# A change to a kernel

A Trainium2 kernel in raw Bass. Each change is traced through the code before it is run; then its result is given, and at the end why.

## The inputs

From the reference program:

~~~python
kernel_name = 'mk_adj_preln_d2_adj_r2_c9d73a'
~~~

The reference program's inputs, by name, type and shape:

~~~text
x: float32 [8, 1024, 384]
adj: float32 [8, 1024, 1024]
L0_gnn_Wq: float32 [384, 384]
L0_gnn_bq: float32 [384]
L0_gnn_Wk: float32 [384, 384]
L0_gnn_bk: float32 [384]
L0_gnn_Wv: float32 [384, 384]
L0_gnn_bv: float32 [384]
L0_gnn_beta: float32 []
L1_gnn_Wq: float32 [384, 384]
L1_gnn_Wk: float32 [384, 384]
L1_gnn_Wv: float32 [384, 384]
L1_gnn_bv: float32 [384]
L1_gnn_Wo: float32 [384, 384]
L1_gnn_bo: float32 [384]
~~~

## The kernel

This version passes the check below.

~~~python
from contextlib import ExitStack
import concourse.bass as bass
from concourse import mybir
F32 = mybir.dt.float32
F32R = mybir.dt.float32r
ALU = mybir.AluOpType
ACT = mybir.ActivationFunctionType
P = 128
B, N, D, H = 8, 1024, 384, 12
HD = D // H
NT = N // P
KD = D // P
HG = P // HD
HALF = 512
GROUPS = B * KD
CHUNK = 256
CHUNKS = N // CHUNK
QT = CHUNK // P
TILES = CHUNKS * HG * QT
CT = HG * QT
TRAIL = 4
LATE = 2
SLOTS = GROUPS * CHUNKS + LATE
EPS = 1e-5
MASKED = -9.0e15
BIG = 3.0e38
GONE = -1.0e30
TINY = 1.0e-30
class Scratch:
    def __init__(self, nc):
        self.q = nc.dram_tensor("q_parts", [GROUPS, 2, P, N], F32).ap()
        self.k = nc.dram_tensor("k_parts", [GROUPS, 2, P, N], F32).ap()
        self.v = nc.dram_tensor("v_rows", [GROUPS, P, NT * P], F32).ap()
        self.o = nc.dram_tensor("attended_t", [SLOTS, P, CHUNK], F32).ap()
        self.x1 = nc.dram_tensor("x_between", [B, N, D], F32).ap()
class Mem:
    def __init__(self, nc, ctx, tag):
        self.nc, self.ctx, self.tag = nc, ctx, tag
        self.holds = self.sem("holds")
    def hold(self, eng, sem, value):
        eng.wait_ge(sem, value)
        eng.sem_inc(self.holds, 1)
    def sb(self, name, shape, dt=F32):
        return self.ctx.enter_context(self.nc.sbuf_tensor(f"{name}_{self.tag}", shape, dt))
    def ps(self, name, shape):
        return self.ctx.enter_context(self.nc.psum_tensor(f"{name}_{self.tag}", shape, F32))
    def sem(self, name):
        return self.ctx.enter_context(self.nc.semaphore(f"{name}_{self.tag}"))
def project(nc, layer, x_in, ident_in, wq_in, wk_in, wv_in, bq_in, bk_in, bv_in, scratch):
    q_scale = float(HD) ** -0.5 if layer == 0 else float(D) ** -0.5
    UNITS = 2 * KD * 2
    with ExitStack() as ctx:
        m = Mem(nc, ctx, f"project{layer}")
        ident = m.sb("ident", [P, P])
        w = m.sb("w", [P, 3, KD, D])
        qk_bias = m.sb("qk_bias", [P, 2, KD])
        v_bias = m.sb("v_bias", [P, D])
        x = m.sb("x", [P, NT, D])
        att = m.sb("att", [P, KD * CHUNKS, CHUNK])
        h = m.sb("h", [P, NT, D])
        stats = m.sb("stats", [P, NT, 6])
        moments = m.sb("moments", [P, NT, 2])
        var = m.sb("var", [P, NT])
        std = m.sb("std", [P, NT])
        rstd = m.sb("rstd", [P, NT])
        h_t = m.sb("h_t", [P, KD, N])
        full = m.sb("full", [P, 2, HALF])
        high = m.sb("high", [P, 2, HALF], F32R)
        low = m.sb("low", [P, 2, HALF], F32R)
        v_out = m.sb("v_out", [P, 2, D])
        turn_ps = m.ps("turn_ps", [P, 2, HALF])
        att_ps = m.ps("att_ps", [P, 2, HALF])
        qk_ps = m.ps("qk_ps", [P, 2, HALF])
        v_ps = m.ps("v_ps", [P, 2, HALF])
        consts_in = m.sem("consts_in")
        x_loaded = m.sem("x_loaded")
        att_loaded = m.sem("att_loaded")
        x_free = m.sem("x_free")
        att_turned = m.sem("att_turned")
        x_added = m.sem("x_added")
        x1_stored = m.sem("x1_stored")
        stats_done = m.sem("stats_done")
        moments_done = m.sem("moments_done")
        var_ready = m.sem("var_ready")
        std_ready = m.sem("std_ready")
        rstd_ready = m.sem("rstd_ready")
        h_ready = m.sem("h_ready")
        h_turned = m.sem("h_turned")
        h_t_ready = m.sem("h_t_ready")
        qk_done = m.sem("qk_done")
        full_ready = m.sem("full_ready")
        high_ready = m.sem("high_ready")
        low_ready = m.sem("low_ready")
        qk_stored = [m.sem(f"qk_stored{i}") for i in range(2)]
        v_done = m.sem("v_done")
        v_ready = m.sem("v_ready")
        v_stored = [m.sem(f"v_stored{i}") for i in range(2)]
        N_CONSTS = 4 + (3 if layer == 0 else 1)
        block = ctx.enter_context(nc.Block())
        @block.sync
        def _(sp):
            for t, src in enumerate((wq_in, wk_in, wv_in)):
                sp.dma_start(w[:, t], src.rearrange("(c p) n -> p c n", p=P)).then_inc(consts_in, 16)
            sp.dma_start(ident[:], ident_in).then_inc(consts_in, 16)
            sp.dma_start(v_bias[:], bv_in.partition_broadcast(P)).then_inc(consts_in, 16)
            if layer == 0:
                sp.dma_start(qk_bias[:, 0, :], bq_in).then_inc(consts_in, 16)
                sp.dma_start(qk_bias[:, 1, :], bk_in).then_inc(consts_in, 16)
            with sp.Fori(0, B) as b:
                if layer == 1:
                    m.hold(sp, x_added, (b + 1) * NT)
                    sp.dma_start(scratch.x1[bass.ds(b, 1)].rearrange("a (t p) d -> p (a t) d", p=P), x[:]).then_inc(x1_stored, 16)
                for u in range(UNITS):
                    tensor, fg, half = u // (2 * KD), u // 2 % KD, u % 2
                    dst = (scratch.q, scratch.k)[tensor]
                    for part, tile, ready in ((0, high, high_ready), (1, low, low_ready)):
                        m.hold(sp, ready, b * UNITS + u + 1)
                        sp.dma_start(dst[bass.ds(b * KD + fg, 1), part, :, half * HALF:(half + 1) * HALF].rearrange("a p n -> (a p) n"),
                                     tile[:, u % 2].bitcast(F32)).then_inc(qk_stored[u % 2], 16)
                for t in range(NT):
                    m.hold(sp, v_ready, b * NT + t + 1)
                    sp.dma_start(scratch.v[bass.ds(b * KD, KD), :, t * P:(t + 1) * P].rearrange("g p f -> p g f"),
                                 v_out[:, t % 2].rearrange("p (g f) -> p g f", g=KD)).then_inc(v_stored[t % 2], 16)
            for i in range(2):
                sp.wait_ge(qk_stored[i], 32 * (UNITS // 2 * B + 1))
                sp.wait_ge(v_stored[i], 16 * (NT // 2 * B + 1))
            if layer == 1:
                sp.wait_ge(x1_stored, 16 * (B + 1))
        @block.gpsimd
        def _(pool):
            pool.nop().then_inc(x_free, NT)
            for i in range(2):
                pool.nop().then_inc(qk_stored[i], 32)
                pool.nop().then_inc(v_stored[i], 16)
            if layer == 1:
                pool.nop().then_inc(x1_stored, 16)
            with pool.Fori(0, B) as b:
                pool.wait_ge(x_free, NT * (b + 1))
                if layer == 1:
                    pool.wait_ge(x1_stored, 16 * (b + 1))
                pool.dma_start(x[:], x_in[bass.ds(b, 1)].rearrange("a (t p) d -> p (a t) d", p=P)).then_inc(x_loaded, 16)
                if layer == 1:
                    pool.dma_start(att[:], scratch.o[bass.ds(b * (KD * CHUNKS) + LATE, KD * CHUNKS)].rearrange("s p n -> p s n")).then_inc(att_loaded, 16)
        @block.scalar
        def _(act):
            with act.Fori(0, B) as b:
                act.wait_ge(var_ready, b + 1)
                nc.scalar.activation(std[:], var[:], ACT.Sqrt).then_inc(std_ready, 1)
                for t in range(NT):
                    act.wait_ge(h_turned, b * NT + t + 1)
                    nc.scalar.activation(h_t[:, :, t * P:(t + 1) * P], turn_ps[:, t % 2, 0:D].rearrange("p (c n) -> p c n", c=KD),
                                         ACT.Relu).then_inc(h_t_ready, 1)
                for u in range(UNITS):
                    act.wait_ge(full_ready, b * UNITS + u + 1)
                    act.wait_ge(qk_stored[u % 2], 32 * (b * (UNITS // 2) + u // 2 + 1))
                    nc.scalar.activation(high[:, u % 2], full[:, u % 2], ACT.Copy).then_inc(high_ready, 1)
        @block.vector
        def _(dve):
            dve.wait_ge(consts_in, 16 * N_CONSTS)
            with dve.Fori(0, B) as b:
                dve.wait_ge(x_loaded, 16 * (b + 1))
                if layer == 1:
                    for t in range(NT):
                        dve.wait_ge(att_turned, b * NT + t + 1)
                        nc.vector.tensor_tensor(x[:, t], x[:, t], att_ps[:, t % 2, 0:D], ALU.add).then_inc(x_added, 1)
                for t in range(NT):
                    if layer == 1:
                        dve.wait_ge(x_added, b * NT + t + 1)
                    nc.vector.bn_stats(stats[:, t], x[:, t]).then_inc(stats_done, 1)
                for t in range(NT):
                    m.hold(dve, stats_done, b * NT + t + 1)
                    nc.vector.bn_aggr(moments[:, t], stats[:, t]).then_inc(moments_done, 1)
                dve.wait_ge(moments_done, (b + 1) * NT)
                nc.vector.tensor_scalar(var[:], moments[:, :, 1], EPS, None, ALU.add).then_inc(var_ready, 1)
                dve.wait_ge(std_ready, b + 1)
                nc.vector.reciprocal(rstd[:], std[:]).then_inc(rstd_ready, 1)
                dve.wait_ge(rstd_ready, b + 1)
                for t in range(NT):
                    nc.vector.tensor_scalar(h[:, t], x[:, t], moments[:, t, 0:1], rstd[:, t:t + 1], ALU.subtract, ALU.mult).then_inc(h_ready, 1)
                dve.wait_ge(h_ready, (b + 1) * NT)
                dve.nop().then_inc(x_free, NT)
                for u in range(UNITS):
                    tensor, fg = u // (2 * KD), u // 2 % KD
                    dve.wait_ge(qk_done, b * UNITS + u + 1)
                    dve.wait_ge(qk_stored[u % 2], 32 * (b * (UNITS // 2) + u // 2 + 1))
                    bias = qk_bias[:, tensor, fg:fg + 1] if layer == 0 else 0.0
                    nc.vector.tensor_scalar(full[:, u % 2], qk_ps[:, u % 2], bias, 1.0 if tensor else q_scale,
                                            ALU.add, ALU.mult).then_inc(full_ready, 1)
                    dve.wait_ge(high_ready, b * UNITS + u + 1)
                    nc.vector.tensor_tensor(low[:, u % 2], full[:, u % 2], high[:, u % 2].bitcast(F32), ALU.subtract).then_inc(low_ready, 1)
                for t in range(NT):
                    dve.wait_ge(v_done, b * NT + t + 1)
                    dve.wait_ge(v_stored[t % 2], 16 * (b * (NT // 2) + t // 2 + 1))
                    nc.vector.tensor_tensor(v_out[:, t % 2], v_ps[:, t % 2, 0:D], v_bias[:], ALU.add).then_inc(v_ready, 1)
        @block.tensor
        def _(pe):
            pe.wait_ge(consts_in, 16 * N_CONSTS)
            with pe.Fori(0, B) as b:
                if layer == 1:
                    pe.wait_ge(att_loaded, 16 * (b + 1))
                    for t in range(NT):
                        if t >= 2:
                            pe.wait_ge(x_added, b * NT + t - 1)
                        for g in range(KD):
                            last = nc.tensor.transpose(att_ps[:, t % 2, g * P:(g + 1) * P],
                                                       att[:, g * CHUNKS + t // QT, (t % QT) * P:(t % QT + 1) * P], ident[:])
                        last.then_inc(att_turned, 1)
                for t in range(NT):
                    pe.wait_ge(h_ready, b * NT + t + 1)
                    if t >= 2:
                        pe.wait_ge(h_t_ready, b * NT + t - 1)
                    for c in range(KD):
                        last = nc.tensor.transpose(turn_ps[:, t % 2, c * P:(c + 1) * P], h[:, t, c * P:(c + 1) * P], ident[:])
                    last.then_inc(h_turned, 1)
                pe.wait_ge(h_t_ready, (b + 1) * NT)
                for u in range(UNITS):
                    tensor, fg, half = u // (2 * KD), u // 2 % KD, u % 2
                    if u >= 2:
                        pe.wait_ge(full_ready, b * UNITS + u - 1)
                    for c in range(KD):
                        last = nc.tensor.matmul(qk_ps[:, u % 2], w[:, tensor, c, fg * P:(fg + 1) * P],
                                                h_t[:, c, half * HALF:(half + 1) * HALF], start=(c == 0), stop=(c == KD - 1))
                    last.then_inc(qk_done, 1)
                for t in range(NT):
                    if t >= 2:
                        pe.wait_ge(v_ready, b * NT + t - 1)
                    for c in range(KD):
                        last = nc.tensor.matmul(v_ps[:, t % 2, 0:D], h_t[:, c, t * P:(t + 1) * P], w[:, 2, c, :],
                                                start=(c == 0), stop=(c == KD - 1))
                    last.then_inc(v_done, 1)
def attend(nc, layer, adj_in, ident_in, beta_in, scratch):
    with ExitStack() as ctx:
        m = Mem(nc, ctx, f"attend{layer}")
        ident = m.sb("ident", [P, P])
        ones = m.sb("ones", [P, HD])
        beta = m.sb("beta", [P, 1])
        q_st = m.sb("q_st", [P, HG, N], F32R)
        k_st = m.sb("k_st", [P, HG, N], F32R)
        v_now = m.sb("v_now", [P, NT, P])
        v_kept = m.sb("v_kept", [P, NT, P])
        bias = m.sb("bias", [P, NT, N])
        rows = m.sb("rows", [P, 4, N])
        neg_max = m.sb("neg_max", [P, TILES])
        if layer == 0:
            adj = m.sb("adj", [P, QT, N])
            masked = m.sb("masked", [P, N])
            shift = neg_max
        else:
            spare = m.sb("spare", [P, N])
            neg_min = m.sb("neg_min", [P, TILES])
            max_zero = m.sb("max_zero", [P, TILES])
            all_zero = m.sb("all_zero", [P, TILES])
            shift = m.sb("shift", [P, TILES])
        probs = m.sb("probs", [P, 2, HG, NT, CHUNK])
        pairs = m.sb("pairs", [P, 2, HG, NT // 2, CHUNK])
        sums_inv = m.sb("sums_inv", [P, 2, CHUNK])
        out_t = m.sb("out_t", [P, 2, CHUNK])
        s_ps = m.ps("s_ps", [P, 2, N])
        t_ps = m.ps("t_ps", [P, 2, HALF])
        o_ps = m.ps("o_ps", [P, 2, HALF])
        consts_in = m.sem("consts_in")
        inited = m.sem("inited")
        qk_loaded = [m.sem(f"qk_loaded{j}") for j in range(HG)]
        adj_loaded = [m.sem(f"adj_loaded{c}") for c in range(CHUNKS)]
        v_loaded = m.sem("v_loaded")
        v_copied = m.sem("v_copied")
        scored = m.sem("scored")
        negated = m.sem("negated")
        checked = m.sem("checked")
        max_zero_ready = m.sem("max_zero_ready")
        all_zero_ready = m.sem("all_zero_ready")
        shift_ready = m.sem("shift_ready") if layer else negated
        score_read = checked if layer else negated
        shifted_ready = m.sem("shifted_ready")
        turned = m.sem("turned")
        exp_done = m.sem("exp_done")
        paired = m.sem("paired")
        pv_done = m.sem("pv_done")
        masked_ready = m.sem("masked_ready")
        weighted = m.sem("weighted")
        bias_ready = m.sem("bias_ready")
        adj_used = m.sem("adj_used")
        sums_ready = m.sem("sums_ready")
        inv_ready = m.sem("inv_ready")
        out_ready = m.sem("out_ready")
        out_stored = [m.sem(f"out_stored{i}") for i in range(2)]
        QK_IN = 16 * 8
        block = ctx.enter_context(nc.Block())
        @block.sync
        def _(sp):
            def load_qk(r, j):
                heads = slice(j * HD, (j + 1) * HD)
                for row, part in enumerate((0, 0, 1, 1)):
                    sp.dma_start(q_st[row * HD:(row + 1) * HD, j].bitcast(F32),
                                 scratch.q[bass.ds(r, 1), part, heads, :].rearrange("a p n -> (a p) n")).then_inc(qk_loaded[j], 16)
                for row, part in enumerate((0, 1, 0, 1)):
                    sp.dma_start(k_st[row * HD:(row + 1) * HD, j].bitcast(F32),
                                 scratch.k[bass.ds(r, 1), part, heads, :].rearrange("a p n -> (a p) n")).then_inc(qk_loaded[j], 16)
            def load_adj(b, c):
                dst = adj[:] if layer == 0 else bias[:, c * QT:(c + 1) * QT]
                sp.dma_start(dst, adj_in[bass.ds(b, 1), c * CHUNK:(c + 1) * CHUNK, :].rearrange("a (t p) n -> p (a t) n", p=P)).then_inc(adj_loaded[c], 16)
            def load_v(r):
                sp.dma_start(v_now[:], scratch.v[bass.ds(r, 1)].rearrange("a p (t f) -> (a p) t f", t=NT)).then_inc(v_loaded, 16)
            def store(n, i):
                m.hold(sp, out_ready, n + 2)
                sp.dma_start(scratch.o[bass.ds(n, 1)].rearrange("a p n -> (a p) n"), out_t[:, i]).then_inc(out_stored[i], 16)
            def group(r, next_r, refill):
                for c in range(CHUNKS):
                    if c == CHUNKS - 1:
                        for j in range(HG // 2):
                            m.hold(sp, scored, r * TILES + c * CT + (j + 1) * QT)
                            load_qk(next_r, j)
                    store(r * CHUNKS + c, c % 2)
                    if c == CHUNKS - 1:
                        for j in range(HG // 2, HG):
                            m.hold(sp, scored, r * TILES + c * CT + (j + 1) * QT)
                            load_qk(next_r, j)
                    if refill is not None:
                        this_b, next_b = refill
                        if layer == 0:
                            m.hold(sp, adj_used, (this_b + 1) * CHUNKS + c)
                        else:
                            m.hold(sp, score_read, r * TILES + (c + 1) * CT + layer)
                        load_adj(next_b, c)
                m.hold(sp, pv_done, r * CHUNKS + CHUNKS - 2 + LATE + 1)
                m.hold(sp, v_copied, r + 2)
                load_v(next_r)
            sp.dma_start(ident[:], ident_in).then_inc(consts_in, 16)
            sp.dma_start(beta[:], beta_in.partition_broadcast(P)).then_inc(consts_in, 16)
            for c in range(CHUNKS):
                if c == 1:
                    for j in range(HG):
                        load_qk(0, j)
                    load_v(0)
                if layer == 0 and c:
                    m.hold(sp, adj_used, c)
                load_adj(0, c)
            with sp.Fori(0, B - 1) as b:
                with sp.Fori(0, KD - 1) as g:
                    group(b * KD + g, b * KD + g + 1, None)
                group(b * KD + KD - 1, b * KD + KD, (b, b + 1))
            for r in range(GROUPS - KD, GROUPS):
                group(r, min(r + 1, GROUPS - 1), (B - 1, B - 1) if r == GROUPS - 1 else None)
            for i in range(LATE):
                store(GROUPS * CHUNKS + i, i)
            for i in range(2):
                sp.wait_ge(out_stored[i], 16 * (SLOTS // 2 + 1))
            for j in range(HG):
                sp.wait_ge(qk_loaded[j], QK_IN * (GROUPS + 1))
            for c in range(CHUNKS):
                sp.wait_ge(adj_loaded[c], 16 * (B + 1))
            sp.wait_ge(v_loaded, 16 * (GROUPS + 1))
        @block.gpsimd
        def _(pool):
            nc.gpsimd.memset(probs[:, 0, :, 0], 1.0).then_inc(inited, 1)
            nc.gpsimd.memset(v_kept[:], 0.0).then_inc(inited, 1)
            nc.gpsimd.memset(ones[:], 1.0).then_inc(inited, 1)
            nc.gpsimd.memset(probs[:, 1], 1.0).then_inc(inited, 1)
            nc.gpsimd.memset(pairs[:], 2.0).then_inc(inited, 1)
            with pool.Fori(0, GROUPS) as r:
                for t in range(TILES):
                    m.hold(pool, shift_ready, r * TILES + t + 1)
                    nc.gpsimd.tensor_scalar(rows[:, t % 4], rows[:, t % 4], -1.0, shift[:, t:t + 1],
                                            ALU.mult, ALU.add).then_inc(shifted_ready, 1)
        @block.scalar
        def _(act):
            act.nop().then_inc(exp_done, 2 * TRAIL)
            for i in range(2):
                act.nop().then_inc(out_stored[i], 16)
            with act.Fori(0, GROUPS) as r:
                for t in range(TILES):
                    c, j, u = t // CT, t // QT % HG, t % QT
                    if t % CT == 0:
                        act.wait_ge(pv_done, r * CHUNKS + c - 2 + LATE + 1)
                    for half in range(2):
                        keys = slice(half * NT // 2, (half + 1) * NT // 2)
                        act.wait_ge(turned, (r * TILES + t) * 2 + half + 1)
                        nc.scalar.activation(probs[:, c % 2, j, keys, u * P:(u + 1) * P],
                                             t_ps[:, half].rearrange("p (k n) -> p k n", k=NT // 2), ACT.Exp).then_inc(exp_done, 1)
        @block.vector
        def _(dve):
            def make_bias(b, c):
                dve.wait_ge(adj_loaded[c], 16 * (b + 1))
                for u in range(QT):
                    n = (b * CHUNKS + c) * QT + u
                    dve.wait_ge(bias_ready, n + 1)
                    nc.vector.tensor_scalar(masked[:], adj[:, u], 0.0, MASKED, ALU.is_le, ALU.mult).then_inc(masked_ready, 1)
                    dve.wait_ge(masked_ready, n + 1)
                    nc.vector.tensor_scalar(adj[:, u], adj[:, u], 0.0, beta[:, 0:1], ALU.max, ALU.mult).then_inc(weighted, 1)
                    dve.wait_ge(weighted, n + 1)
                    nc.vector.tensor_tensor(bias[:, c * QT + u], adj[:, u], masked[:], ALU.add).then_inc(bias_ready, 1)
                dve.wait_ge(bias_ready, (b * CHUNKS + c + 1) * QT + 1)
                dve.nop().then_inc(adj_used, 1)
            def finish(n, n_half, i):
                dve.wait_ge(pv_done, n + 1)
                nc.vector.reciprocal(sums_inv[:, i], o_ps[:, i, CHUNK:]).then_inc(inv_ready, 1)
                dve.wait_ge(inv_ready, n + 1)
                dve.wait_ge(out_stored[i], 16 * (n_half + 1))
                nc.vector.tensor_tensor(out_t[:, i], o_ps[:, i, 0:CHUNK], sums_inv[:, i], ALU.mult).then_inc(out_ready, 1)
            def group(b, r, refill_b):
                for t in range(TILES):
                    c, qi = t // CT, t // CT * QT + t % QT
                    n = r * TILES + t
                    if layer == 1 and t % CT == 0:
                        dve.wait_ge(adj_loaded[c], 16 * (b + 1))
                    m.hold(dve, scored, n + 1)
                    nc.vector.tensor_tensor_reduce(out=rows[:, t % 4], in0=s_ps[:, t % 2], in1=bias[:, qi], scale=-1.0, scalar=BIG,
                                                   op0=ALU.add, op1=ALU.min, accum_out=neg_max[:, t:t + 1]).then_inc(negated, 1)
                    if layer == 1:
                        dve.wait_ge(negated, n + 1)
                        m.hold(dve, checked, n + 1)
                        nc.vector.tensor_tensor_reduce(out=spare[:], in0=s_ps[:, t % 2], in1=bias[:, qi], scale=-1.0, scalar=-BIG,
                                                       op0=ALU.add, op1=ALU.max, accum_out=neg_min[:, t:t + 1]).then_inc(checked, 1)
                        nc.vector.tensor_scalar(max_zero[:, t:t + 1], neg_max[:, t:t + 1], 0.0, GONE, ALU.is_equal, ALU.mult).then_inc(max_zero_ready, 1)
                        dve.wait_ge(checked, n + 2)
                        dve.wait_ge(max_zero_ready, n + 1)
                        nc.vector.scalar_tensor_tensor(all_zero[:, t:t + 1], neg_min[:, t:t + 1], 0.0, max_zero[:, t:t + 1],
                                                       ALU.is_equal, ALU.mult).then_inc(all_zero_ready, 1)
                        dve.wait_ge(all_zero_ready, n + 1)
                        nc.vector.tensor_tensor(shift[:, t:t + 1], all_zero[:, t:t + 1], neg_max[:, t:t + 1], ALU.add).then_inc(shift_ready, 1)
                    if t % QT == 1:
                        before = (t - TRAIL) % TILES
                        buf, j = before // CT % 2, before // QT % HG
                        dve.wait_ge(exp_done, 2 * (n + 1))
                        nc.vector.tensor_tensor(pairs[:, buf, j], probs[:, buf, j, 0:NT // 2], probs[:, buf, j, NT // 2:], ALU.add).then_inc(paired, 1)
                    if t % CT == 3:
                        finish(r * CHUNKS + c, r * (CHUNKS // 2) + c // 2, c % 2)
                    if t == 2 * CT:
                        dve.wait_ge(v_loaded, 16 * (r + 1))
                        dve.wait_ge(pv_done, r * CHUNKS - 1 + LATE + 1)
                        nc.vector.tensor_copy(v_kept[:], v_now[:]).then_inc(v_copied, 1)
                    if refill_b is not None and layer == 0 and t % CT == CT - 1:
                        dve.wait_ge(negated, n + 1)
                        make_bias(refill_b, c)
            dve.nop().then_inc(bias_ready, 1)
            dve.nop().then_inc(out_ready, 1)
            dve.nop().then_inc(v_copied, 1)
            dve.nop().then_inc(checked, 1)
            dve.wait_ge(consts_in, 32)
            dve.wait_ge(inited, 5)
            if layer == 0:
                for c in range(CHUNKS):
                    make_bias(0, c)
            with dve.Fori(0, B) as b:
                with dve.Fori(0, KD - 1) as g:
                    group(b, b * KD + g, None)
                group(b, b * KD + KD - 1, b + 1)
            for j in range(HG - TRAIL // QT, HG):
                dve.wait_ge(exp_done, 2 * (GROUPS * TILES + TRAIL))
                nc.vector.tensor_tensor(pairs[:, 1, j], probs[:, 1, j, 0:NT // 2], probs[:, 1, j, NT // 2:], ALU.add).then_inc(paired, 1)
            for i in range(LATE):
                n = GROUPS * CHUNKS + i
                finish(n, n // 2, i)
        @block.tensor
        def _(pe):
            def score(t, n):
                c, j, u = t // CT, t // QT % HG, t % QT
                queries = slice((c * QT + u) * P, (c * QT + u + 1) * P)
                for half in range(2):
                    last = nc.tensor.matmul(s_ps[:, t % 2, half * HALF:(half + 1) * HALF], q_st[:, j, queries],
                                            k_st[:, j, half * HALF:(half + 1) * HALF], start=True, stop=True)
                last.then_inc(scored, 1)
            def values(i, v, kt):
                for j in range(HG):
                    last = nc.tensor.matmul(o_ps[j * HD:(j + 1) * HD, i, 0:CHUNK], v[:, kt, j * HD:(j + 1) * HD],
                                            probs[:, i, j, kt], start=(kt == 0), stop=(kt == NT - 1), skip_group_check=True)
                return last
            def sums(i, kp):
                for j in range(HG):
                    last = nc.tensor.matmul(o_ps[j * HD:(j + 1) * HD, i, CHUNK:], ones[:], pairs[:, i, j, kp],
                                            start=False, stop=(kp == NT // 2 - 1), skip_group_check=True)
                return last
            pe.wait_ge(inited, 5)
            pe.wait_ge(consts_in, 32)
            values(0, v_kept, 0)
            sums(0, 0).then_inc(pv_done, 1)
            for t in range(2):
                pe.wait_ge(qk_loaded[t // QT], QK_IN)
                score(t, t)
            with pe.Fori(0, GROUPS) as r:
                for t in range(TILES):
                    c = t // CT
                    n = r * TILES + t
                    ahead = t + 2
                    if ahead % TILES < CT and ahead % QT == 0:
                        pe.wait_ge(qk_loaded[ahead % TILES // QT], QK_IN * (r + 1 + ahead // TILES))
                    pe.wait_ge(score_read, n + 1 + layer)
                    score(ahead % TILES, n + 2)
                    pe.wait_ge(shifted_ready, n + 1)
                    for half in range(2):
                        pe.wait_ge(exp_done, (n + TRAIL - 1) * 2 + half + 1)
                        for k in range(NT // 2):
                            kt = half * NT // 2 + k
                            last = nc.tensor.transpose(t_ps[:, half, k * P:(k + 1) * P], rows[:, t % 4, kt * P:(kt + 1) * P], ident[:])
                        last.then_inc(turned, 1)
                    if t % CT == 0:
                        pe.wait_ge(exp_done, 2 * (n + TRAIL))
                        pe.wait_ge(out_ready, r * CHUNKS + c + 1)
                        if c == 0:
                            pe.wait_ge(v_copied, r + 1)
                        if c == 1:
                            pe.wait_ge(v_loaded, 16 * (r + 1))
                    kt = t % CT
                    values((c + 1) % 2, v_now if c else v_kept, kt)
                    if kt >= NT // 2:
                        if kt == NT // 2:
                            pe.wait_ge(paired, (r * CHUNKS + c) * HG + HG // 2)
                        last = sums((c + 1) % 2, kt - NT // 2)
                    if kt == NT - 1:
                        last.then_inc(pv_done, 1)
            pe.wait_ge(exp_done, 2 * (GROUPS * TILES + TRAIL))
            pe.wait_ge(out_ready, GROUPS * CHUNKS + 1)
            pe.wait_ge(v_copied, GROUPS + 1)
            for kt in range(NT):
                values(1, v_kept, kt)
            pe.wait_ge(paired, GROUPS * CHUNKS * HG + HG // 2)
            for kp in range(NT // 2):
                last = sums(1, kp)
            last.then_inc(pv_done, 1)
def finish(nc, wo_in, bo_in, scratch, out):
    with ExitStack() as ctx:
        m = Mem(nc, ctx, "finish")
        w = m.sb("w", [P, KD, D])
        bo = m.sb("bo", [P, D])
        x = m.sb("x", [P, 2, NT, D])
        att = m.sb("att", [P, 2, KD * CHUNKS, CHUNK])
        y_ps = m.ps("y_ps", [P, 2, HALF])
        consts_in = m.sem("consts_in")
        loaded = [m.sem(f"loaded{i}") for i in range(2)]
        biased = m.sem("biased")
        multiplied = m.sem("multiplied")
        added = m.sem("added")
        stored = [m.sem(f"stored{i}") for i in range(2)]
        block = ctx.enter_context(nc.Block())
        @block.sync
        def _(sp):
            sp.dma_start(w[:], wo_in.rearrange("(c p) n -> p c n", p=P)).then_inc(consts_in, 16)
            sp.dma_start(bo[:], bo_in.partition_broadcast(P)).then_inc(consts_in, 16)
            def load(b, i):
                sp.dma_start(x[:, i], scratch.x1[bass.ds(b, 1)].rearrange("a (t p) d -> p (a t) d", p=P)).then_inc(loaded[i], 16)
                sp.dma_start(att[:, i], scratch.o[bass.ds(b * (KD * CHUNKS) + LATE, KD * CHUNKS)].rearrange("s p n -> p s n")).then_inc(loaded[i], 16)
            for i in range(2):
                load(i, i)
            for b in range(B):
                i = b % 2
                sp.wait_ge(added, (b + 1) * NT)
                sp.dma_start(out[b].rearrange("(t p) d -> p t d", p=P), x[:, i]).then_inc(stored[i], 16)
                if b + 2 < B:
                    sp.wait_ge(stored[i], 16 * (b // 2 + 1))
                    load(b + 2, i)
            for i in range(2):
                sp.wait_ge(stored[i], 16 * (B // 2))
        @block.vector
        def _(dve):
            dve.wait_ge(consts_in, 32)
            with dve.Fori(0, B, 2) as b0:
                for i in range(2):
                    dve.wait_ge(loaded[i], 32 * (b0 // 2 + 1))
                    for t in range(NT):
                        n = (b0 + i) * NT + t
                        nc.vector.tensor_tensor(x[:, i, t], x[:, i, t], bo[:], ALU.add).then_inc(biased, 1)
                        dve.wait_ge(multiplied, n + 1)
                        dve.wait_ge(biased, n + 1)
                        nc.vector.tensor_tensor(x[:, i, t], x[:, i, t], y_ps[:, t % 2, 0:D], ALU.add).then_inc(added, 1)
        @block.tensor
        def _(pe):
            pe.wait_ge(consts_in, 32)
            dummy = None
            for b in range(B):
                i = b % 2
                pe.wait_ge(loaded[i], 32 * (b // 2 + 1))
                for t in range(NT):
                    n = b * NT + t
                    if n >= 2:
                        pe.wait_ge(added, n - 1)
                    for g in range(KD):
                        last = nc.tensor.matmul(y_ps[:, t % 2, 0:D], att[:, i, g * CHUNKS + t // QT, (t % QT) * P:(t % QT + 1) * P],
                                                w[:, g, :], start=(g == 0), stop=(g == KD - 1))
                    last.then_inc(multiplied, 1)
def build(nc, x, adj, wq0, bq0, wk0, bk0, wv0, bv0, beta, wq1, wk1, wv1, bv1, wo1, bo1, ident, out):
    scratch = Scratch(nc)
    project(nc, 0, x, ident, wq0, wk0, wv0, bq0, bk0, bv0, scratch)
    attend(nc, 0, adj, ident, beta, scratch)
    project(nc, 1, x, ident, wq1, wk1, wv1, None, None, bv1, scratch)
    attend(nc, 1, adj, ident, beta, scratch)
    finish(nc, wo1, bo1, scratch, out)
def kernel(**inputs):
    import numpy as np
    import concourse.bacc as bacc
    from concourse.bass_utils import run_bass_kernel_spmd
    a = {k: np.asarray(v) for k, v in inputs.items()}
    arrays = {
        "x": a["x"], "adj": a["adj"],
        "wq0": a["L0_gnn_Wq"], "bq0": a["L0_gnn_bq"].reshape(KD, P).T, "wk0": a["L0_gnn_Wk"], "bk0": a["L0_gnn_bk"].reshape(KD, P).T,
        "wv0": a["L0_gnn_Wv"], "bv0": a["L0_gnn_bv"], "beta": a["L0_gnn_beta"].reshape(1),
        "wq1": a["L1_gnn_Wq"].T, "wk1": a["L1_gnn_Wk"].T, "wv1": a["L1_gnn_Wv"].T, "bv1": a["L1_gnn_bv"],
        "wo1": a["L1_gnn_Wo"].T, "bo1": a["L1_gnn_bo"],
        "ident": np.eye(P, dtype=np.float32),
    }
    arrays = {f"in_{k}": np.ascontiguousarray(v) for k, v in arrays.items()}
    nc = bacc.Bacc("TRN2", target_bir_lowering=False, num_devices=1)
    args = [nc.dram_tensor(k, v.shape, mybir.dt.from_np(v.dtype), kind="ExternalInput").ap() for k, v in arrays.items()]
    args.append(nc.dram_tensor("out_y", (B, N, D), F32, kind="ExternalOutput").ap())
    build(nc, *args)
    r = run_bass_kernel_spmd(nc, [arrays], core_ids=[0])
    return r.results[0]["out_y"]
~~~

## The check

Each version is built for the chip and then run in the instruction-level simulator with its race detector on. The run must end, and the outputs must be finite and agree with the reference within bounds. A version can fail by a data race, a semaphore race, a deadlock, NaN or inf, wrong values, a read of memory that it has not written, or a refusal by the build. The simulator fills memory that was never written with NaN and refuses most reads of bytes that still belong to an earlier tile. The race detector takes semaphore waits and drains, with what follows from them, as order. Queue order serves between TensorE's matmuls and transposes, except in the row-tile case below; on another engine it does not order a compute instruction's write after an earlier compute instruction's read, whatever the distance. It also counts as data races, when nothing orders them, two engines on one PSUM bank and 32-partition quadrant, reads included; two matmuls from different row tiles of one tiling mode into one bank and quadrant; and two Pool instructions in which different Q7 cores both read or both write the same 16 partitions, the cores being counted from each operand's start partition. A wait on an engine's compute instruction covers its earlier compute instructions. Most reads of SBUF or PSUM bytes last written under another tensor's name are refused, padding included.

## Change 1, to the kernel above

~~~diff
--- before.py
+++ after.py
@@ -18,6 +18,7 @@
 QT = CHUNK // P
 TILES = CHUNKS * HG * QT
 CT = HG * QT
+DIVIDE_AT = 2
 TRAIL = 4
 LATE = 2
 SLOTS = GROUPS * CHUNKS + LATE
@@ -243,7 +244,7 @@
         neg_max = m.sb("neg_max", [P, TILES])
         if layer == 0:
             adj = m.sb("adj", [P, QT, N])
-            masked = m.sb("masked", [P, N])
+            masked = m.sb("masked", [P, QT, N])
             shift = neg_max
         else:
             spare = m.sb("spare", [P, N])
@@ -253,7 +254,7 @@
             shift = m.sb("shift", [P, TILES])
         probs = m.sb("probs", [P, 2, HG, NT, CHUNK])
         pairs = m.sb("pairs", [P, 2, HG, NT // 2, CHUNK])
-        sums_inv = m.sb("sums_inv", [P, 2, CHUNK])
+        undivided = m.sb("undivided", [P, 2, HALF])
         out_t = m.sb("out_t", [P, 2, CHUNK])
         s_ps = m.ps("s_ps", [P, 2, N])
         t_ps = m.ps("t_ps", [P, 2, HALF])
@@ -276,12 +277,11 @@
         exp_done = m.sem("exp_done")
         paired = m.sem("paired")
         pv_done = m.sem("pv_done")
+        positive_ready = m.sem("positive_ready")
+        sign_ready = m.sem("sign_ready")
         masked_ready = m.sem("masked_ready")
-        weighted = m.sem("weighted")
         bias_ready = m.sem("bias_ready")
-        adj_used = m.sem("adj_used")
-        sums_ready = m.sem("sums_ready")
-        inv_ready = m.sem("inv_ready")
+        taken = m.sem("taken")
         out_ready = m.sem("out_ready")
         out_stored = [m.sem(f"out_stored{i}") for i in range(2)]
         QK_IN = 16 * 8
@@ -302,7 +302,7 @@
             def load_v(r):
                 sp.dma_start(v_now[:], scratch.v[bass.ds(r, 1)].rearrange("a p (t f) -> (a p) t f", t=NT)).then_inc(v_loaded, 16)
             def store(n, i):
-                m.hold(sp, out_ready, n + 2)
+                m.hold(sp, out_ready, n + LATE + 1)
                 sp.dma_start(scratch.o[bass.ds(n, 1)].rearrange("a p n -> (a p) n"), out_t[:, i]).then_inc(out_stored[i], 16)
             def group(r, next_r, refill):
                 for c in range(CHUNKS):
@@ -318,7 +318,7 @@
                     if refill is not None:
                         this_b, next_b = refill
                         if layer == 0:
-                            m.hold(sp, adj_used, (this_b + 1) * CHUNKS + c)
+                            m.hold(sp, bias_ready, ((this_b + 1) * CHUNKS + c) * QT)
                         else:
                             m.hold(sp, score_read, r * TILES + (c + 1) * CT + layer)
                         load_adj(next_b, c)
@@ -333,7 +333,7 @@
                         load_qk(0, j)
                     load_v(0)
                 if layer == 0 and c:
-                    m.hold(sp, adj_used, c)
+                    sp.wait_ge(bias_ready, c * QT)
                 load_adj(0, c)
             with sp.Fori(0, B - 1) as b:
                 with sp.Fori(0, KD - 1) as g:
@@ -352,6 +352,10 @@
             sp.wait_ge(v_loaded, 16 * (GROUPS + 1))
         @block.gpsimd
         def _(pool):
+            def divide(n, n_half, i):
+                pool.wait_ge(taken, n + 2)
+                pool.wait_ge(out_stored[i], 16 * (n_half + 1))
+                nc.gpsimd.tensor_tensor(out_t[:, i], undivided[:, i, 0:CHUNK], undivided[:, i, CHUNK:], ALU.divide).then_inc(out_ready, 1)
             nc.gpsimd.memset(probs[:, 0, :, 0], 1.0).then_inc(inited, 1)
             nc.gpsimd.memset(v_kept[:], 0.0).then_inc(inited, 1)
             nc.gpsimd.memset(ones[:], 1.0).then_inc(inited, 1)
@@ -362,12 +366,31 @@
                     m.hold(pool, shift_ready, r * TILES + t + 1)
                     nc.gpsimd.tensor_scalar(rows[:, t % 4], rows[:, t % 4], -1.0, shift[:, t:t + 1],
                                             ALU.mult, ALU.add).then_inc(shifted_ready, 1)
+                    if t % CT == DIVIDE_AT:
+                        c = t // CT
+                        divide(r * CHUNKS + c, r * (CHUNKS // 2) + c // 2, c % 2)
+            for i in range(LATE):
+                n = GROUPS * CHUNKS + i
+                divide(n, n // 2, i)
         @block.scalar
         def _(act):
-            act.nop().then_inc(exp_done, 2 * TRAIL)
-            for i in range(2):
-                act.nop().then_inc(out_stored[i], 16)
-            with act.Fori(0, GROUPS) as r:
+            def bias_part(b, c, step):
+                u, op = step // 3, step % 3
+                n = (b * CHUNKS + c) * QT + u
+                if op == 0:
+                    act.wait_ge(adj_loaded[c], 16 * (b + 1))
+                    nc.scalar.activation(adj[:, u], adj[:, u], ACT.Relu).then_inc(positive_ready, 1)
+                elif op == 1:
+                    act.wait_ge(positive_ready, n + 1)
+                    nc.scalar.activation(masked[:, u], adj[:, u], ACT.Sign).then_inc(sign_ready, 1)
+                else:
+                    act.wait_ge(sign_ready, n + 1)
+                    nc.scalar.activation(masked[:, u], masked[:, u], ACT.Copy, bias=MASKED, scale=-MASKED).then_inc(masked_ready, 1)
+            def take(n, i):
+                act.wait_ge(pv_done, n + 1)
+                act.wait_ge(out_ready, n + LATE - 1)
+                nc.scalar.activation(undivided[:, i], o_ps[:, i], ACT.Copy).then_inc(taken, 1)
+            def group(r, refill_b):
                 for t in range(TILES):
                     c, j, u = t // CT, t // QT % HG, t % QT
                     if t % CT == 0:
@@ -377,26 +400,33 @@
                         act.wait_ge(turned, (r * TILES + t) * 2 + half + 1)
                         nc.scalar.activation(probs[:, c % 2, j, keys, u * P:(u + 1) * P],
                                              t_ps[:, half].rearrange("p (k n) -> p k n", k=NT // 2), ACT.Exp).then_inc(exp_done, 1)
+                    if t % CT == 0:
+                        take(r * CHUNKS + c, c % 2)
+                    elif refill_b is not None and layer == 0 and t % CT <= 3 * QT:
+                        bias_part(refill_b, c, t % CT - 1)
+            act.nop().then_inc(exp_done, 2 * TRAIL)
+            act.nop().then_inc(taken, 1)
+            for i in range(2):
+                act.nop().then_inc(out_stored[i], 16)
+            act.wait_ge(consts_in, 32)
+            if layer == 0:
+                for c in range(CHUNKS):
+                    if c:
+                        act.wait_ge(bias_ready, c * QT)
+                    for step in range(3 * QT):
+                        bias_part(0, c, step)
+            with act.Fori(0, B) as b:
+                with act.Fori(0, KD - 1) as g:
+                    group(b * KD + g, None)
+                group(b * KD + KD - 1, b + 1)
+            for i in range(LATE):
+                take(GROUPS * CHUNKS + i, i)
         @block.vector
         def _(dve):
-            def make_bias(b, c):
-                dve.wait_ge(adj_loaded[c], 16 * (b + 1))
-                for u in range(QT):
-                    n = (b * CHUNKS + c) * QT + u
-                    dve.wait_ge(bias_ready, n + 1)
-                    nc.vector.tensor_scalar(masked[:], adj[:, u], 0.0, MASKED, ALU.is_le, ALU.mult).then_inc(masked_ready, 1)
-                    dve.wait_ge(masked_ready, n + 1)
-                    nc.vector.tensor_scalar(adj[:, u], adj[:, u], 0.0, beta[:, 0:1], ALU.max, ALU.mult).then_inc(weighted, 1)
-                    dve.wait_ge(weighted, n + 1)
-                    nc.vector.tensor_tensor(bias[:, c * QT + u], adj[:, u], masked[:], ALU.add).then_inc(bias_ready, 1)
-                dve.wait_ge(bias_ready, (b * CHUNKS + c + 1) * QT + 1)
-                dve.nop().then_inc(adj_used, 1)
-            def finish(n, n_half, i):
-                dve.wait_ge(pv_done, n + 1)
-                nc.vector.reciprocal(sums_inv[:, i], o_ps[:, i, CHUNK:]).then_inc(inv_ready, 1)
-                dve.wait_ge(inv_ready, n + 1)
-                dve.wait_ge(out_stored[i], 16 * (n_half + 1))
-                nc.vector.tensor_tensor(out_t[:, i], o_ps[:, i, 0:CHUNK], sums_inv[:, i], ALU.mult).then_inc(out_ready, 1)
+            def make_bias(b, c, u):
+                m.hold(dve, masked_ready, (b * CHUNKS + c) * QT + u + 1)
+                nc.vector.scalar_tensor_tensor(bias[:, c * QT + u], adj[:, u], beta[:, 0:1], masked[:, u],
+                                               ALU.mult, ALU.add).then_inc(bias_ready, 1)
             def group(b, r, refill_b):
                 for t in range(TILES):
                     c, qi = t // CT, t // CT * QT + t % QT
@@ -423,24 +453,23 @@
                         buf, j = before // CT % 2, before // QT % HG
                         dve.wait_ge(exp_done, 2 * (n + 1))
                         nc.vector.tensor_tensor(pairs[:, buf, j], probs[:, buf, j, 0:NT // 2], probs[:, buf, j, NT // 2:], ALU.add).then_inc(paired, 1)
-                    if t % CT == 3:
-                        finish(r * CHUNKS + c, r * (CHUNKS // 2) + c // 2, c % 2)
                     if t == 2 * CT:
                         dve.wait_ge(v_loaded, 16 * (r + 1))
                         dve.wait_ge(pv_done, r * CHUNKS - 1 + LATE + 1)
                         nc.vector.tensor_copy(v_kept[:], v_now[:]).then_inc(v_copied, 1)
-                    if refill_b is not None and layer == 0 and t % CT == CT - 1:
+                    if refill_b is not None and layer == 0 and t // QT % HG == HG - 1:
                         dve.wait_ge(negated, n + 1)
-                        make_bias(refill_b, c)
-            dve.nop().then_inc(bias_ready, 1)
-            dve.nop().then_inc(out_ready, 1)
+                        make_bias(refill_b, c, t % QT)
+            dve.nop().then_inc(out_ready, LATE)
             dve.nop().then_inc(v_copied, 1)
             dve.nop().then_inc(checked, 1)
             dve.wait_ge(consts_in, 32)
             dve.wait_ge(inited, 5)
             if layer == 0:
                 for c in range(CHUNKS):
-                    make_bias(0, c)
+                    for u in range(QT):
+                        make_bias(0, c, u)
+                dve.wait_ge(bias_ready, CHUNKS * QT)
             with dve.Fori(0, B) as b:
                 with dve.Fori(0, KD - 1) as g:
                     group(b, b * KD + g, None)
@@ -448,9 +477,6 @@
             for j in range(HG - TRAIL // QT, HG):
                 dve.wait_ge(exp_done, 2 * (GROUPS * TILES + TRAIL))
                 nc.vector.tensor_tensor(pairs[:, 1, j], probs[:, 1, j, 0:NT // 2], probs[:, 1, j, NT // 2:], ALU.add).then_inc(paired, 1)
-            for i in range(LATE):
-                n = GROUPS * CHUNKS + i
-                finish(n, n // 2, i)
         @block.tensor
         def _(pe):
             def score(t, n):
@@ -495,7 +521,7 @@
                         last.then_inc(turned, 1)
                     if t % CT == 0:
                         pe.wait_ge(exp_done, 2 * (n + TRAIL))
-                        pe.wait_ge(out_ready, r * CHUNKS + c + 1)
+                        pe.wait_ge(taken, r * CHUNKS + c + 1)
                         if c == 0:
                             pe.wait_ge(v_copied, r + 1)
                         if c == 1:
@@ -509,7 +535,7 @@
                     if kt == NT - 1:
                         last.then_inc(pv_done, 1)
             pe.wait_ge(exp_done, 2 * (GROUPS * TILES + TRAIL))
-            pe.wait_ge(out_ready, GROUPS * CHUNKS + 1)
+            pe.wait_ge(taken, GROUPS * CHUNKS + 1)
             pe.wait_ge(v_copied, GROUPS + 1)
             for kt in range(NT):
                 values(1, v_kept, kt)
~~~

### Trace

1. Diff, in order.
- Adds `DIVIDE_AT = 2`. `masked` becomes [P, QT, N]. `sums_inv` becomes `undivided` [P, 2, HALF].
- Semaphores: adds `positive_ready`, `sign_ready` and `taken`; drops `weighted`, `adj_used`, `sums_ready` and `inv_ready`.
- SP: `store` waits `out_ready` at `n + LATE + 1`. The adjacency refill waits `bias_ready` instead of `adj_used`.
- Pool: gains `divide`, at t % 8 == 2 and twice at the end.
- ACT: gains `bias_part` (Relu, Sign, Copy), `take` (o_ps bank into `undivided`), a prologue and a nested loop.
- DVE: `make_bias` is one instruction per row block; `finish` is gone; `out_ready` is seeded with 2.
- PE: waits `taken` instead of `out_ready`.

2. Space, layer 0, per partition in KiB: q_st 16, k_st 16, v_now 4, v_kept 4, bias 32, rows 16, adj 8, masked 8, probs 64, pairs 32, undivided 4, out_t 2, total 206. In bytes this is 210944, plus ident 512, ones 128, beta 4 and neg_max 128, giving 211716. About 208 KiB is 212992, so roughly 1.2 KiB remains, more than small padding of `beta` would take. Layer 1 swaps 16 KiB for spare's 4 KiB. PSUM stays at 4 + 2 + 2 banks.

3. Operands. `take` reads PSUM on ACT and writes SBUF. `divide` on Pool reads only SBUF, as an engine without PSUM access must. The Copy computes 9e15 * sign - 9e15, which gives 0 or -9e15, finite. Does `take` read unwritten PSUM? At n = 0, `values(0, v_kept, 0)` writes columns 0:256 and `sums(0, 0)` writes 256:512 in all four quadrants. All 512 columns exist and the denominator is positive.

4. `taken` counts. It is seeded with 1 by ACT. `take(n)` brings it to n + 2, which is what `divide(n)` waits for. PE at chunk n waits n + 1, meaning take n-1 is done, and then writes bank (c+1)%2, the bank take n-1 read. At n = 0 the seed alone suffices and bank 1 is untaken; at n = 1 PE needs 2, so take 0 has left bank 0. The end waits GROUPS*CHUNKS + 1 = 97, take 95 finished. Balanced.

5. `out_ready` counts. It is seeded with 2 in a single DVE increment; divide n brings it to n + 3, matching the store's wait. `take(n)` waits n + 1, so divide n-2 has read `undivided[i]`. Could other increments satisfy the n = 1 wait (2)? Divide 0 needs take 0, which itself needs the DVE seed, so the seed always comes first. The out_t reuse is guarded by `out_stored[i]` at 16*(n_half+1).

6. Adjacency prologue. SP loads chunk 0. ACT waits `adj_loaded[0]` at 16 and runs six steps; DVE makes two bias rows. At c = 1 SP waits `bias_ready` 2, and first loads q, k and v without any wait on scores. Chunks 2 and 3 wait 4 and 6. DVE then waits 8 before group 0. This part moves.

7. Refill, first trip: b = 0, r = 2, TILES = 32, CT = 8. DVE used to wait for the refilled adjacency only at t % CT == CT - 1, after that tile's reduction. Now ACT waits for it in `bias_part(refill_b, c, 0)`, called at t % CT == 1, straight after that tile's exponentials. Does SP always load early enough? For c = 0, 1, 2 the SP sequence is `store(r*CHUNKS+c)`, hold `bias_ready`, `load_adj`. The store needs divide n at Pool's chunk tile 2.
- Its shift comes from DVE's tile 2, scored at PE chunk iteration 0, and `take(n)` ran at chunk tile 0.
- The previous chunk's bias rows are issued by DVE at its tiles 6 and 7.
Neither needs an ACT instruction behind the blocked wait, so these chunks pass.

8. Refill chunk c = 3 differs. SP runs `for j in range(HG // 2, HG): m.hold(sp, scored, r * TILES + c * CT + (j + 1) * QT)` before reaching `load_adj(next_b, c)`. For j = 3 the hold is r*32 + 24 + 8 = r*32 + 32, meaning tile 31 of the group must be scored before the load is issued.

9. What does tile 31 need? PE issues `score(ahead)` for t + 2, so tile 31 is scored in iteration 29. Its transposes wait `exp_done` at (n + 3)*2 + half + 1. With the seed of 8, iteration t with half 1 needs both exponentials of tile t - 1. For iteration 26 that is tile 25; for iteration 27 it is tile 26.

10. Where is ACT? In chunk 3 it does tile 24 and its take, then tile 25 (t % CT = 1), then `act.wait_ge(adj_loaded[c], 16 * (b + 1))` with b = 1, c = 3: value 32. The prologue's `load_adj(0, 3)` supplied 16. The only other contribution by then is `load_adj(1, 3)`, the load behind SP's hold. Tile 26's exponentials are behind this wait in ACT's stream.

11. Closing the circle: PE finishes iteration 26, issues score 29 in iteration 27, and waits for tile 26's exponentials. `scored` stops at r*32 + 30 = 94. SP passes the j = 2 hold (94) and stands at j = 3, needing 96. ACT needs SP's load, SP needs PE's score 31, PE needs ACT's tile 26. No branch bypasses the three waits, and no timing changes their order. The old placement at tile 31 let SP's hold of 96 be met first.

12. Remaining places. `masked[:, u]` reuse is ordered through `bias_ready`, SP's load and `adj_loaded`. Removing DVE's `bias_ready` wait in the refill leaves ordering through later `negated`, Pool, PE and `exp_done` waits before those bias rows are read next. Layer 1 runs no `bias_part`, but it is never reached.

13. Weighing: the counts for `taken`, `out_ready` and `out_stored` balance, and the tight space sum fits. The three-way wait in layer 0's group 2, chunk 3 is certain on every schedule and no earlier race was found. The forecast is a run that stops there: ACT on `adj_loaded[3]` ≥ 32, SP on `scored` ≥ 96, PE on `exp_done`.

Verdict before the run: it deadlocks (chance of passing: 3 in 100).

### Result

The version was refused by the build.

~~~text
AssertionError: tensor_tensor on nc.gpsimd: divide with in0 dt.float32, in1 dt.float32 and out dt.float32 has no Pool-engine datapath: with a floating-point out the Pool engine runs only pow, or add, subtract and mult on floating-point inputs (neuron-cc: NCC_IBIR766 "the Pool engine only supports pow/add/subtract/mult for float TensorTensor", or NCC_IXCG966 / NCC_IXCG083 when in0 is a 32- or 64-bit integer); use nc.vector.tensor_tensor
  line 609, in build: attend(nc, 0, adj, ident, beta, scratch)
  line 353, in attend: @block.gpsimd
  line 371, in _: divide(r * CHUNKS + c, r * (CHUNKS // 2) + c // 2, c % 2)
  line 358, in divide: nc.gpsimd.tensor_tensor(out_t[:, i], undivided[:, i, 0:CHUNK], undivided[:, i, CHUNK:], ALU.divide).then_inc(out_ready, 1)
~~~

## Trying a fix

The message refuses `divide` with float32 inputs and output on `nc.gpsimd`. The call in `divide`, reached from the Pool loop, passes `ALU.divide`; the change wrote it in place of the DVE's `reciprocal` and `mult`. No step of the trace found this. A repair can invert the denominators elsewhere and leave Pool a permitted operation: DVE inverts `undivided[:, i, CHUNK:]` after `taken`, and Pool multiplies after a new `inv_ready`. This keeps the ACT evacuation and Pool's share. The two tail calls use the same `divide`, so DVE must invert twice there too. Behind the refusal stands the wait of steps 8 to 11: ACT needs the last adjacency load, which SP issues only after `scored` has tile 31. The refill therefore moves before the second `load_qk` loop.

~~~diff
--- before.py
+++ after.py
@@ -283,4 +283,5 @@
         bias_ready = m.sem("bias_ready")
         taken = m.sem("taken")
+        inv_ready = m.sem("inv_ready")
         out_ready = m.sem("out_ready")
         out_stored = [m.sem(f"out_stored{i}") for i in range(2)]
@@ -312,8 +313,4 @@
                             load_qk(next_r, j)
                     store(r * CHUNKS + c, c % 2)
-                    if c == CHUNKS - 1:
-                        for j in range(HG // 2, HG):
-                            m.hold(sp, scored, r * TILES + c * CT + (j + 1) * QT)
-                            load_qk(next_r, j)
                     if refill is not None:
                         this_b, next_b = refill
@@ -323,4 +320,8 @@
                             m.hold(sp, score_read, r * TILES + (c + 1) * CT + layer)
                         load_adj(next_b, c)
+                    if c == CHUNKS - 1:
+                        for j in range(HG // 2, HG):
+                            m.hold(sp, scored, r * TILES + c * CT + (j + 1) * QT)
+                            load_qk(next_r, j)
                 m.hold(sp, pv_done, r * CHUNKS + CHUNKS - 2 + LATE + 1)
                 m.hold(sp, v_copied, r + 2)
@@ -354,7 +355,7 @@
         def _(pool):
             def divide(n, n_half, i):
-                pool.wait_ge(taken, n + 2)
+                pool.wait_ge(inv_ready, n + 1)
                 pool.wait_ge(out_stored[i], 16 * (n_half + 1))
-                nc.gpsimd.tensor_tensor(out_t[:, i], undivided[:, i, 0:CHUNK], undivided[:, i, CHUNK:], ALU.divide).then_inc(out_ready, 1)
+                nc.gpsimd.tensor_tensor(out_t[:, i], undivided[:, i, 0:CHUNK], undivided[:, i, CHUNK:], ALU.mult).then_inc(out_ready, 1)
             nc.gpsimd.memset(probs[:, 0, :, 0], 1.0).then_inc(inited, 1)
             nc.gpsimd.memset(v_kept[:], 0.0).then_inc(inited, 1)
@@ -424,4 +425,7 @@
         @block.vector
         def _(dve):
+            def invert(n, i):
+                dve.wait_ge(taken, n + 2)
+                nc.vector.reciprocal(undivided[:, i, CHUNK:], undivided[:, i, CHUNK:]).then_inc(inv_ready, 1)
             def make_bias(b, c, u):
                 m.hold(dve, masked_ready, (b * CHUNKS + c) * QT + u + 1)
@@ -454,4 +458,6 @@
                         dve.wait_ge(exp_done, 2 * (n + 1))
                         nc.vector.tensor_tensor(pairs[:, buf, j], probs[:, buf, j, 0:NT // 2], probs[:, buf, j, NT // 2:], ALU.add).then_inc(paired, 1)
+                    if t % CT == DIVIDE_AT:
+                        invert(r * CHUNKS + c, c % 2)
                     if t == 2 * CT:
                         dve.wait_ge(v_loaded, 16 * (r + 1))
@@ -478,4 +484,6 @@
                 dve.wait_ge(exp_done, 2 * (GROUPS * TILES + TRAIL))
                 nc.vector.tensor_tensor(pairs[:, 1, j], probs[:, 1, j, 0:NT // 2], probs[:, 1, j, NT // 2:], ALU.add).then_inc(paired, 1)
+            for i in range(LATE):
+                invert(GROUPS * CHUNKS + i, i)
         @block.tensor
         def _(pe):
~~~

Pool keeps only a float `mult`. `inv_ready` reaches n + 1 at inversion n, and `out_ready` guards reuse of `undivided`; no space is added. In chunk 3, DVE and Pool can finish tile 26 before ACT passes tile 25, so the store and then the load are issued. Layer 1 loads the last two heads later, but they are needed only in the next group. The remaining risk is a refusal or race in the untried ACT steps. Chance of passing: 77 in 100.

The patched version passed the check.

The run confirms that the build accepts Pool's multiply and that the check passes; the patched version was not run on a chip. The patch cures the refusal but returns the reciprocal to DVE. No run tested the moved refill alone; in layer 1 it puts two head loads behind `score_read`, which limiting the move to layer 0 would avoid. "Pool keeps only a float `mult`" holds for `divide`; Pool's `tensor_scalar` also uses `ALU.add`.

## Why change 1 failed

The rule comes from the build's own message about `tensor_tensor`: with a floating-point output, the Pool engine runs only pow, or add, subtract and mult on floating-point inputs. It is applied while the Pool block is built, so no count, wait or timing enters into it. Before the change the quotient was formed on `nc.vector` by `reciprocal` and `ALU.mult`, and Pool's elementwise work used only `ALU.mult` and `ALU.add`.

On a chip. The build refuses this version, so no program exists and nothing reaches a chip.

The trace in hindsight. Step 3 went wrong. It cleared the instruction with "`divide` on Pool reads only SBUF, as an engine without PSUM access must". That tests memory access and assumes that the operation itself is available. The change altered both the engine and the operation, so `ALU.divide` on Pool was new and needed a check of its own.

The deadlock of steps 8 to 11 recounts correctly from the printed waits, but it was never run, because the build stopped first. A refusal is met before any hang, so step 13 and the verdict forecast the wrong outcome. The patched version does not have that circle: SP issues chunk 3's adjacency load ahead of the hold for tile 31. The counts in steps 2, 4 and 5 stand.

To carry over. When elementwise work moves to the Pool engine, check the ALU operation together with the dtypes of inputs and output, not only whether the operands lie in SBUF. Here the message rules out a floating-point divide in `tensor_tensor`.
